# A change to a kernel

A Trainium2 kernel in raw Bass. Each change is traced through the code before it is run; then its result is given, and at the end why.

## The inputs

From the reference program:

~~~python
kernel_name = 'mk_adj_ffn_d1_adj_r2_e019e5'
_drawn_inputs = setup_inputs
def setup_inputs(seed: int=0):
    np.random.seed(seed)
    _w = jnp.asarray
    def _rec_inputs():
        import jax
        import jax.numpy as jnp
        _gk = jax.random.key(seed)
        x = -0.0005207 + 1.001 * jax.random.normal(jax.random.fold_in(_gk, 1), (8192, 128), jnp.float32)
        _a = jax.random.bernoulli(jax.random.fold_in(_gk, 2), 0.000488281, (8192, 8192))
        _a = jnp.logical_or(_a, jnp.swapaxes(_a, -1, -2))
        _a = jnp.logical_or(_a, jnp.eye(8192, dtype=bool))
        _af = _a.astype(jnp.float32)
        _af = _af * jax.random.uniform(jax.random.fold_in(_gk, 3), (8192, 8192), jnp.float32, 0.05, 1)
        adj = _af
        return (x, adj)
    x, adj = _rec_inputs()
    def _L0_gnn_setup():
        import jax, jax.numpy as jnp
        import numpy as np
        N = 4096
        F_IN = 128
        F_OUT = 128
        key = jax.random.key(seed)
        k1, k2, k3 = jax.random.split(key, 3)
        H = jax.random.normal(k1, (N, F_IN), dtype=jnp.float32)
        A_tilde = jax.random.uniform(k2, (N, N), dtype=jnp.float32)
        limit = np.sqrt(6.0 / (F_IN + F_OUT)).astype(np.float32)
        W = jax.random.uniform(k3, (F_IN, F_OUT), dtype=jnp.float32, minval=-limit, maxval=limit)
        return {'H': H, 'A_tilde': A_tilde, 'W': W}
    _L0_gnn_all = _L0_gnn_setup()
    _L0_gnn_in = {k: v for k, v in _L0_gnn_all.items() if k in ('W',)}
    del _L0_gnn_all
    def _L0_ffn_setup():
        import jax, jax.numpy as jnp
        import numpy as np
        B, K, D = (256, 16, 128)
        E = 32
        H = int(D * 0.25)
        key = jax.random.key(seed)
        ks = jax.random.split(key, 7)
        d_rs = D ** (-0.5)
        h_rs = H ** (-0.5)
        x = jax.random.normal(ks[0], (B, K, D), dtype=jnp.float32)
        router_w = jax.random.uniform(ks[1], (E, D), jnp.float32, -d_rs, d_rs)
        router_b = jax.random.uniform(ks[2], (E,), jnp.float32, -d_rs, d_rs)
        W1 = jax.random.uniform(ks[3], (E, D, H), jnp.float32, -h_rs, h_rs)
        b1 = jax.random.uniform(ks[4], (E, H), jnp.float32, -h_rs, h_rs)
        W2 = jax.random.uniform(ks[5], (E, H, D), jnp.float32, -d_rs, d_rs)
        b2 = jax.random.uniform(ks[6], (E, D), jnp.float32, -d_rs, d_rs)
        return {'x': x, 'router_w': router_w, 'router_b': router_b, 'W1': W1, 'b1': b1, 'W2': W2, 'b2': b2}
    _L0_ffn_all = _L0_ffn_setup()
    _L0_ffn_in = {k: v for k, v in _L0_ffn_all.items() if k in ('router_w', 'router_b', 'W1', 'b1', 'W2', 'b2')}
    del _L0_ffn_all
    return {'x': x, 'adj': adj, 'L0_gnn_W': _L0_gnn_in['W'], 'L0_ffn_router_w': _L0_ffn_in['router_w'], 'L0_ffn_router_b': _L0_ffn_in['router_b'], 'L0_ffn_W1': _L0_ffn_in['W1'], 'L0_ffn_b1': _L0_ffn_in['b1'], 'L0_ffn_W2': _L0_ffn_in['W2'], 'L0_ffn_b2': _L0_ffn_in['b2']}
def setup_inputs(seed=0):
    import zlib
    import numpy as np
    out = dict(_drawn_inputs(seed))
    spreads = {}
    factors = {'L0_ffn_b1': 4.286}
    for name, (base, spread) in spreads.items():
        noise = np.random.default_rng([zlib.crc32(name.encode()), seed]).standard_normal(out[name].shape)
        drawn = base * np.exp(spread * noise) if base else spread * noise
        out[name] = jnp.asarray(drawn.astype(out[name].dtype))
    for name, factor in factors.items():
        out[name] = (out[name] * factor).astype(out[name].dtype)
    return out
~~~

## The kernel

This version passes the check below. Parts that the changes do not touch are left out, as marked.

~~~python
from contextlib import ExitStack
import concourse.bass as bass
from concourse import mybir
def gnn_ffn_kernel(nc, x, adj, adj_t, pack, gnn_w, router_w, router_b, w1, b1, w2, b2, out):
    F32, BF16, U32, I32 = mybir.dt.float32, mybir.dt.bfloat16, mybir.dt.uint32, mybir.dt.int32
    ALU, ACT, AX = mybir.AluOpType, mybir.ActivationFunctionType, mybir.AxisListType
    N, D = x.shape
    E, _, HID = w1.shape
    P = 128
    SQ = 32
    A = B = P // SQ
    G = A * B
    ROWS = G * SQ
    STRIPS = N // ROWS
    TQ = 4
    QS = STRIPS // TQ
    HB = B // 2
# ... lines 18 to 21 left out
    EC = P // HID
    SLICES = E // EC
    EPS = 1e-5
    RAW = 3
    SLOTS = 21
# ... lines 27 to 38 stand in the diff
    order2 = [s for s in reversed(range(STRIPS)) if not kept(s, STRIPS - 1)]
    def pieces_of(n):
# ... lines 41 to 58 left out
    place = {p: i for i, (p, _) in enumerate(phase1)}
# ... lines 60 to 71 left out
    before, n = {}, 0
# ... lines 73 to 95 left out
    ffn = [s for s in range(STRIPS) if s not in order2] + order2
    ready = [done_2[s] - 1 - N1 if s in order2 else 0 for s in ffn]
    end = len(phase2) - 1
    QUARTERS = 4
    steps_at = {}
    def step(i, *what):
        steps_at.setdefault(i, []).append(what)
    at = -8
    for n in range(NR):
        at = max(ready[n], at + 8)
        step(at, "message", n)
# ... lines 107 to 117 stand in the diff
        step(at + 7, "choose", n)
# ... lines 119 to 130 stand in the diff
    step(at + 5, "route", m)
    step(at + 7, "choose", m)
# ... lines 133 to 148 stand in the diff
            return ctx.enter_context(nc.sbuf_tensor(name, shape, dt))
        def sem(name):
            return ctx.enter_context(nc.semaphore(name))
        raw = sb("raw", [P, RAW, HG, CW])
        turned = sb("turned", [P, SLOTS, HB, ROWS])
        g = sb("g", [P, STRIPS, B, D])
        prod = sb("prod", [P, STRIPS, ROWS])
# ... lines 156 to 158 left out
        ident = sb("ident", [P, P])
# ... lines 160 to 166 left out
        b1_t = sb("b1_t", [P, SLICES])
        b2_sum = sb("b2_sum", [3 * E, D], BF16)
        xs = sb("xs", [P, 2, B, D])
        stats = sb("stats", [P, B, 6])
        mv = sb("mv", [P, B, 2])
        rstd = sb("rstd", [P, 2, B])
# ... lines 173 to 178 stand in the diff
        w2_sb = spare(1, 0, SLICES * D).rearrange("p (c d) -> p c d", c=SLICES)
# ... lines 180 to 189 stand in the diff
        b2_part = spare(6, B * D + 2 * D, 3 * D // 2).bitcast(BF16)[0:3 * E, :]\
            .rearrange("p (k d) -> p k d", k=3)
        which = spare(7, 0, B * P)
        count = spare(7, B * P, B * E).rearrange("p (b e) -> p b e", b=B)
        ident_b = spare(7, B * P + B * E, P // 2).bitcast(BF16)
        number = spare(7, B * P + B * E + P // 2, P // 2).bitcast(BF16)[0:E, :]
# ... lines 196 to 198 left out
        def slot(p):
            kind, k, _ = slot_of[p]
# ... lines 201 to 209 left out
        raw_flat = raw[:, :, :, :].rearrange("p k g c -> p (k g c)")
        cut = [0]
        def room(size):
# ... lines 213 to 227 stand in the diff
            cut2[0] += size
# ... lines 229 to 248 stand in the diff
        po = banks[6]
        pm = banks[7]
        rt, rz, ro = banks[2], banks[3], banks[4]
# ... lines 252 to 286 left out
        f_relu = sem("f_relu")
# ... lines 288 to 299 stand in the diff
        tile_in = [sem(f"tile_in{i}") for i in range(TILE_RING)]
        r_turned = sem("r_turned")
        r_t = sem("r_t")
        r_z = sem("r_z")
        r_hid = sem("r_hid")
# ... lines 305 to 313 stand in the diff
        @block.sync
        def _(sp):
            for n, (s, u, q) in enumerate(chunks1):
                if n >= RAW:
                    m = n - RAW
                    if pieces_of(m):
                        sp.wait_ge(piece_turned, landed[pieces_of(m)[-1]] + 1)
                    if summed_upto[m]:
                        sp.wait_ge(raw_summed, summed_upto[m])
                    sp.wait_ge(raw_by_act, act_upto[m])
                sp.dma_start(raw[:, n % RAW, :, :], adj[s, u, q]).then_inc(raw_in[n % RAW], 16)
            def load_piece(p):
                s, t, h = p
                if slot_free[p] > 0:
                    sp.wait_ge(piece_used, slot_free[p])
                sp.dma_start(slot(p), adj_t[s, t, h]).then_inc(piece_in[slot_of[p][1]], 16)
            def load_weights(k):
                if k == 0:
                    sp.wait_ge(f_tile_experts, 1)
                if k >= RING:
                    sp.wait_ge(r_o, k - RING + 1)
                _, experts_of = nc.values_load_multi_w_load_instructions(
                    tile_expert[0:1, TG * k:TG * k + TG], engines=[mybir.EngineType.SP], min_val=0, max_val=E - 1)
                for j, e in enumerate(experts_of):
                    sp.dma_start(weights[(TG * k + j) % WEIGHTS],
                                 pack[bass.ds(e, 1)].rearrange("o p f -> (o p) f")).then_inc(weights_in[k % RING], 16)
# ... lines 340 to 350 stand in the diff
                if i == FIRST_GROUP + AHEAD:
# ... lines 352 to 361 stand in the diff
            pool.memset(quads[:, :, :], 0.0).then_inc(const_pool, 1)
            pool.memset(eps[:, :], EPS).then_inc(const_pool, 1)
            pool.wait_ge(const_pool, 3)
            pool.affine_select(out=ident[:, :], in_=ident[:, :], compare_op=ALU.not_equal, fill=1.0, base=0,
                               pattern=[[-1, P]], channel_multiplier=1).then_inc(const_pool, 1)
            for a in range(A):
                pool.affine_select(out=quads[:, :, :], in_=quads[:, :, :], compare_op=ALU.not_equal, fill=1.0,
                                   base=-SQ * a, pattern=[[0, A], [-1, SQ]], channel_multiplier=1)\
                    .then_inc(const_pool, 1)
                pool.wait_ge(const_pool, 5 + a)
            def load_x(k, s):
                if 2 <= k < STRIPS + 2:
                    pool.wait_ge(g_ready, 2 * (k - 1))
# ... lines 375 to 382 stand in the diff
                pool.dma_start(b2_sb[E * k:E * k + E, :], b2).then_inc(b2_in, 16)
            pool.dma_start(w1_sb, w1.rearrange("e d h -> d e h")).then_inc(experts_in, 16)
            pool.dma_start(w2_sb, w2.rearrange("(c e) h d -> (e h) c d", e=EC)).then_inc(experts_in, 16)
            pool.iota(count, pattern=[[0, B], [1, E]], base=-E, channel_multiplier=0,
                      allow_small_or_imprecise_dtypes=True).then_inc(experts_set, 1)
            pool.tensor_copy(ident_b, ident[:, :]).then_inc(experts_set, 1)
            pool.iota(which[0:E, 0:P], pattern=[[0, P]], base=0, channel_multiplier=1,
                      allow_small_or_imprecise_dtypes=True).then_inc(experts_set, 1)
            for e in range(EC):
                pool.wait_ge(experts_set, 3 + e)
                pool.iota(member[HID * e:HID * e + HID, :], pattern=[[EC, SLICES]], base=e, channel_multiplier=0,
                          allow_small_or_imprecise_dtypes=True).then_inc(experts_set, 1)
# ... lines 395 to 449 stand in the diff
            act.dma_start(rw_nat[:, :], router_w).then_inc(const_dma, 16)
            act.dma_start(b1_nat[:, :], b1.rearrange("(c e) h -> c (e h)", e=EC)).then_inc(const_dma, 16)
            act.dma_start(rb[:, :], router_b.rearrange("(o e) -> o e", o=1).broadcast_to((P, E)))\
# ... lines 453 to 461 left out
            def save(s):
                act.wait_ge(piece_used, done_1[s])
                nc.scalar.activation(prod[:, s, :], open_1[s % BANKS1][:, :], ACT.Copy).then_inc(prod_saved, 1)
# ... lines 465 to 472 left out
            for n, (s, u, q) in enumerate(chunks1):
# ... lines 474 to 489 left out
                if n == 2:
                    act.wait_ge(const_turned, 1)
                    nc.scalar.activation(rw_t[:, :], pm[:, 0:E], ACT.Copy)
                    nc.scalar.activation(b1_t[:, :], pm[:, E:E + SLICES], ACT.Copy).then_inc(const_kept, 1)
# ... lines 494 to 498 left out
                save(r)
# ... lines 500 to 507 stand in the diff
                ins.then_inc(f_msg, 1)
                norm_root_(STRIPS + n)
            def flip(n):
                act.wait_ge(f_y_turned, n + 1)
                nc.scalar.activation(y_t[n % 2], pm[:, :], ACT.Copy).then_inc(f_y_t, 1)
            def choose(n):
                act.wait_ge(f_hot_turned, n - NR + 1)
                nc.scalar.activation(hot_t[n % 2], pm[0:3 * E, :], ACT.Copy).then_inc(f_hot, 1)
            def group(k):
# ... lines 517 to 523 stand in the diff
                        w = weights[(TG * (k - 1) + j) % WEIGHTS]
# ... lines 525 to 534 stand in the diff
                    if n > NR:
                        act.wait_ge(f_hid, SLICES * (n - NR))
                    nc.scalar.activation(which, pm[:, :], ACT.Copy).then_inc(f_which, 1)
# ... lines 538 to 557 left out
        def _(dve):
            links = [0]
            def chain(ins):
                links[0] += 1
                ins.then_inc(dve_chain, 1)
                dve.wait_ge(dve_chain, links[0])
# ... lines 564 to 586 left out
            def finish_sums(s, u):
                mine = slice(HB * u, HB * u + HB)
# ... lines 589 to 591 left out
                nc.vector.tensor_tensor(g[:, s, mine, :], xs[:, s % 2, mine, :],
                                        rowscale[:, s, mine].unsqueeze(2).broadcast_to((P, HB, D)),
                                        ALU.mult).then_inc(g_ready, 1)
# ... lines 595 to 604 left out
            for n, (s, u, q) in enumerate(chunks1):
                dve.wait_ge(raw_in[n % RAW], CHUNK_IN * (n // RAW + 1))
                if act_groups[n] < HG:
                    nc.vector.tensor_reduce(part[:, s % 2, u, act_groups[n]:HG, q], raw[:, n % RAW, act_groups[n]:HG, :],
                                            AX.X, ALU.add).then_inc(raw_summed, 1)
# ... lines 610 to 618 left out
            def merge(s):
                dve.wait_ge(piece_used, done_2[s])
                dve.wait_ge(prod_saved, STRIPS)
                nc.vector.tensor_tensor(prod[:, s, :], open_2[s % BANKS2][:, :], prod[:, s, :], ALU.add)\
                    .then_inc(prod_saved, 1)
            def message(n):
                k = STRIPS + n
# ... lines 626 to 633 stand in the diff
            def route(n):
                def wide(v):
# ... lines 636 to 642 stand in the diff
                chain(nc.vector.tensor_reduce(best[:, :], logit[:, :, :], AX.X, ALU.max))
                chain(nc.vector.tensor_tensor(hit[:, :, :], logit[:, :, :], wide(best[:, :]), ALU.is_equal))
# ... lines 645 to 651 stand in the diff
                    dve.wait_ge(f_hot_turned, n - NR)
                nc.vector.tensor_tensor(onehot, count[:, :, :].unsqueeze(2).broadcast_to((P, B, 3, E)),
                                        first[:, :].unsqueeze(2).unsqueeze(3).broadcast_to((P, B, 3, E)),
# ... lines 655 to 692 stand in the diff
                    if k >= 2:
                        dve.wait_ge(r_z, k - 1)
                    nc.vector.tensor_copy(y_tile_t[k % 2], rt[:, :]).then_inc(r_t, 1)
                if k >= 2:
# ... lines 697 to 708 stand in the diff
                    k = SLICES * (n - NR) + c
                    dve.wait_ge(f_relu, k + 1)
                    nc.vector.scalar_tensor_tensor(hid[k % 3], which, member[:, c:c + 1], hid[k % 3],
                                                   ALU.is_equal, ALU.mult).then_inc(f_hid, 1)
            def emit(n):
                dve.wait_ge(f_o_part, SLICES * (n - NR + 1))
                nc.vector.scalar_tensor_tensor(x1[:, n % 2, :, :], po[:, :].rearrange("p (b f) -> p b f", b=B), 0.0,
                                               x1[:, n % 2, :, :], ALU.max, ALU.add).then_inc(f_res, 1)
            for i in range(TAIL):
# ... lines 718 to 721 left out
                for what, *n in steps_at.get(i, []):
                    if what == "message":
                        message(*n)
                    elif what == "route":
                        route(*n)
                    elif what == "experts":
                        experts(*n)
                    elif what == "emit":
# ... lines 730 to 741 stand in the diff
            pe.wait_ge(const_dma, 16 * CONST_DMAS)
            nc.tensor.transpose(pm[:, 0:E], rw_nat[:, :], ident[0:E, 0:E])
            nc.tensor.transpose(pm[:, E:E + SLICES], b1_nat[:, :], ident[0:SLICES, 0:SLICES])\
# ... lines 745 to 796 left out
            def message(n):
                s = ffn[n]
                pe.wait_ge(prod_saved, saved_2.get(s, STRIPS))
                if 1 <= n <= NR:
                    pe.wait_ge(f_ranked, n)
# ... lines 802 to 819 left out
            def choose(n):
                pe.wait_ge(f_onehot, n + 1)
                for b in range(B):
                    ins = nc.tensor.matmul(pm[0:3 * E, b * P:b * P + P], onehot[:, b, :, :], ident_b,
                                           start=True, stop=True)
# ... lines 825 to 831 stand in the diff
                                     hot[:, b, :].unsqueeze(1).broadcast_to((P, B - 1 - b, E)),
                                     start=False, stop=False, skip_group_check=True)
                for b in range(B):
# ... lines 835 to 840 stand in the diff
                if k < GROUPS:
                    pe.wait_ge(tile_in[k % TILE_RING], 16 * (k // TILE_RING + 1))
# ... lines 843 to 850 stand in the diff
                    pe.wait_ge(weights_in[k1 % RING], 16 * TG * (k1 // RING + 1))
# ... lines 852 to 854 left out
                    for j in range(TG):
                        ins = nc.tensor.matmul(rz[0:HID, P * j:P * j + P], weights_of(k1, j)[:, 0:HID],
                                               y_tile_t[k1 % 2][:, P * j:P * j + P], start=True, stop=True)
                    ins.then_inc(r_z, 1)
                if 0 <= k - 2 < GROUPS:
                    k2 = k - 2
# ... lines 861 to 867 stand in the diff
                                               weights_of(k2, j)[0:HID + 1, HID:HID + D], start=True, stop=True)
                    ins.then_inc(r_o, 1)
            def experts(n, quarter):
                def hidden(c):
# ... lines 872 to 876 left out
                    if n == STRIPS - 2 and c < 2:
                        pe.wait_ge(r_res, GROUPS)
# ... lines 879 to 881 left out
                def output(c):
                    k = SLICES * (n - NR) + c
                    if c == 0:
                        if n == NR:
                            pe.wait_ge(b2_split, 1)
                        else:
                            pe.wait_ge(f_res, n - NR)
# ... lines 889 to 910 left out
            for i in range(TAIL):
                if i < len(phase2):
                    multiply(phase2[i])
                for what, *n in steps_at.get(i, []):
# ... lines 915 to 918 left out
                    elif what == "route":
                        route(*n)
                    elif what == "choose":
                        choose(*n)
                    elif what == "experts":
# ... lines 924 to 929 stand in the diff
        "L0_ffn_b2"]
def kernel(**inputs):
# ... lines 932 to 937 left out
    first = adj.reshape(16, 4, 32, 2, 2, 4, 4, 4, 32, 4).transpose(0, 3, 5, 7, 2, 4, 1, 9, 6, 8)
# ... lines 939 to 957 left out
~~~

## The check

Each version is built for the chip and then run in the instruction-level simulator with its race detector on. The run must end, and the outputs must be finite and agree with the reference within bounds. A version can fail by a data race, a semaphore race, a deadlock, NaN or inf, wrong values, a read of memory that it has not written, or a refusal by the build. The simulator fills memory that was never written with NaN and refuses most reads of bytes that still belong to an earlier tile. The race detector takes semaphore waits and drains, with what follows from them, as order. Queue order serves between TensorE's matmuls and transposes, except in the row-tile case below; on another engine it does not order a compute instruction's write after an earlier compute instruction's read, whatever the distance. It also counts as data races, when nothing orders them, two engines on one PSUM bank and 32-partition quadrant, reads included; two matmuls from different row tiles of one tiling mode into one bank and quadrant; and two Pool instructions in which different Q7 cores both read or both write the same 16 partitions, the cores being counted from each operand's start partition. A wait on an engine's compute instruction covers its earlier compute instructions. Most reads of SBUF or PSUM bytes last written under another tensor's name are refused, padding included.

## Change 1, to the kernel above

~~~diff
--- before.py
+++ after.py
@@ -27,12 +27,14 @@
     SLOTS2 = 10
     BANKS1, BANKS2 = 6, 2
     LATE = 2
-    NR = 12
+    NR = 14
     BLOCKS = NR * B
     TILES = BLOCKS + E - 1
     TG = 4
     GROUPS = -(-TILES // TG)
     PACKED = HID + D + 1
+    WIDE = 2 * D + 1
+    NOWHERE = 1 << 20
     def kept(s, t):
         return t <= s + KEEP[s]
     chunks1 = [(s, u, q) for s in range(STRIPS) for u in range(2) for q in reversed(range(QS))]
@@ -107,11 +109,11 @@
         step(at + 4, "flip", n)
         step(at + 5, "route", n)
         step(at + 7, "rank", n)
-    step(at + 7, "place")
-    PLACED = at + 7
-    at += 15
+        step(at + 9, "mark", n)
+    PLACED = at + 9
+    FIRST_GROUP = PLACED + 9
     for n in range(NR, STRIPS - 2):
-        at = max(ready[n], at)
+        at = max(ready[n], PLACED + 1)
         step(at, "message", n)
         step(at + 4, "flip", n)
         step(at + 5, "route", n)
@@ -119,12 +121,11 @@
         for c in range(QUARTERS):
             step(at + 8, "experts", n, c)
         step(at + 9, "emit", n)
-        at += 9
-    FIRST_GROUP = at + 1
+        FIRST_GROUP = max(FIRST_GROUP, at + 10)
     for k in range(GROUPS + 2):
-        step(min(end - 1, FIRST_GROUP + k // 2), "group", k)
+        step(min(end - 1, FIRST_GROUP + k), "group", k)
     m, n = STRIPS - 2, STRIPS - 1
-    at = max(ready[m], FIRST_GROUP + GROUPS // 2 + 1)
+    at = max(ready[m], FIRST_GROUP) + 1
     assert at + 7 < end
     step(at, "message", m)
     step(at + 4, "flip", m)
@@ -133,16 +134,14 @@
     steps_at.setdefault(end, []).extend([
         ("experts", m, 0), ("message", n), ("experts", m, 1), ("flip", n), ("experts", m, 2),
         ("route", n), ("experts", m, 3), ("choose", n), ("emit", m)])
-    adds = {0: range(0, 4), 1: range(4, 7), 3: range(7, 9)}
     for c in range(QUARTERS):
-        steps_at[end] += [("experts", n, c)] + [("add", k) for k in adds.get(c, ())]
-    steps_at[end] += [("emit", n)] + [("add", k) for k in range(9, NR)]
+        steps_at[end] += [("experts", n, c)]
+    steps_at[end] += [("emit", n)]
     TAIL = end + 1
     x_v = x.rearrange("(s p b) f -> s p b f", s=STRIPS, b=B)
     out_v = out.rearrange("(s p b) f -> s p b f", s=STRIPS, b=B)
-    y_rows = nc.dram_tensor("y_rows", (GROUPS * TG * P, D), F32, kind="Internal").ap()
-    z_rows = nc.dram_tensor("z_rows", (GROUPS * TG * P, D), F32, kind="Internal").ap()
-    y_rows_v, z_rows_v = (v.rearrange("(g k p) f -> g p k f", k=TG, p=P) for v in (y_rows, z_rows))
+    sorted_rows = nc.dram_tensor("sorted_rows", (GROUPS * TG * P, WIDE), F32, kind="Internal").ap()
+    sorted_v = sorted_rows.rearrange("(g k p) f -> g p k f", k=TG, p=P)
     ctx = ExitStack()
     with ctx:
         def sb(name, shape, dt=F32):
@@ -173,6 +172,7 @@
         best = sb("best", [P, B])
         first = sb("first", [P, B])
         discard = sb("discard", [P, 2, CW], BF16)
+        no_row = sb("no_row", [P, WIDE])
         def spare(k, at, size):
             return turned[:, SLOTS - 8 + k, :, :].rearrange("p b r -> p (b r)")[:, at:at + size]
         w1_sb = spare(0, 0, E * HID).rearrange("p (e h) -> p e h", e=E)
@@ -180,10 +180,10 @@
         hid = [spare(2, 0, B * P), spare(2, B * P, B * P), spare(6, B * D, B * P)]
         x1 = spare(3, 0, 2 * B * D).rearrange("p (k b d) -> p k b d", k=2, b=B)
         def x1_of(n):
-            return prod[:, ffn[n], :].rearrange("p (b d) -> p b d", b=B) if n < NR else x1[:, n % 2, :, :]
+            return row_of(n)[:, :, D:2 * D] if n < NR else x1[:, n % 2, :, :]
         y = spare(6, 0, B * D).rearrange("p (b d) -> p b d", b=B)
         def y_of(n):
-            return y_all[n].rearrange("p (b d) -> p b d", b=B) if n < NR else y
+            return row_of(n)[:, :, 0:D] if n < NR else y
         hot_t = [spare(5, k * B * P // 2, B * P // 2).bitcast(BF16)[0:3 * E, :] for k in range(2)]
         logit, hit = (spare(4, B * P + k * B * E, B * E).rearrange("p (b e) -> p b e", b=B) for k in range(2))
         b2_sb, b2_rest = (spare(6, B * D + k * D, D)[0:3 * E, :] for k in range(2))
@@ -213,15 +213,20 @@
             cut[0] += size
             assert cut[0] <= RAW * HG * CW
             return raw_flat[:, cut[0] - size:cut[0]]
-        y_all = [room(B * D) for _ in range(NR)]
+        ROW_RING = 3
+        row = [room(B * WIDE).rearrange("p (b f) -> p b f", b=B) for _ in range(ROW_RING)]
+        def row_of(n):
+            return row[n % ROW_RING]
         hid_r = [room(TG * P) for _ in range(2)]
         RING = 7
         WEIGHTS = RING * TG
-        weights_at = cut[0]
         weights = [room(PACKED + 3)[:, 0:PACKED] for _ in range(WEIGHTS)]
-        TILE_RING, RES_RING = 4, 4
-        y_tile, res, y_tile_t = y_all[0:TILE_RING], y_all[TILE_RING:TILE_RING + RES_RING], y_all[8:10]
-        scratch = raw_flat[:, weights_at:cut[0]]
+        RES_RING = 7
+        res = [room(TG * D) for _ in range(RES_RING)]
+        TILE_RING = 5
+        prod_flat = prod[:, STRIPS - 11:STRIPS, :].rearrange("p s r -> p (s r)")
+        tile = [prod_flat[:, TG * WIDE * k:TG * WIDE * k + TG * WIDE].rearrange("p (k f) -> p k f", k=TG)
+                for k in range(TILE_RING)]
         cut2 = [SLOTS2 * HB * ROWS]
         turned_flat = turned[:, :, :, :].rearrange("p k b r -> p (k b r)")
         def room2(size):
@@ -229,20 +234,24 @@
             assert cut2[0] <= (SLOTS - 8) * HB * ROWS
             return turned_flat[:, cut2[0] - size:cut2[0]]
         y_t = [room2(B * P), spare(4, 0, B * P)]
-        onehot_all = room2(BLOCKS * E // 2).bitcast(BF16).rearrange("p (n b e) -> p n b e", n=NR, b=B)
+        y_tile_t = [room2(TG * P) for _ in range(2)]
+        onehot_r = [room2(B * E // 2).bitcast(BF16).rearrange("p (b e) -> p b e", b=B) for _ in range(2)]
         lower = room2(P // 2).bitcast(BF16)
         ones = room2(P // 2).bitcast(BF16)
-        upto = room2(E * E // 2).bitcast(BF16).rearrange("p (e f) -> p e f", e=E)
-        full = room2(BLOCKS)
-        tile_no = room2(GROUPS * TG)
-        rank_all = room2(BLOCKS)
-        chosen = room2(BLOCKS)
+        one = room2(E)
+        steps = room2(TG)
+        tile_row = room2(GROUPS * TG)
+        opens_tile = room2(B * GROUPS * TG // 2).bitcast(BF16).rearrange("p (b k) -> p b k", b=B)
+        expert_no = room2(B).bitcast(BF16)[:, 0:B]
+        rank_row = room2(B)
         pos = room2(BLOCKS).bitcast(U32)
-        run = room2(E)
-        taken, last_tile, base = room2(E), room2(E), room2(E)
-        ranks = room2(B * E).rearrange("p (b e) -> p b e", b=B)
-        tile_e = room2(GROUPS * TG)
+        run, upto = [room2(E) for _ in range(2)], [room2(E) for _ in range(2)]
+        held, behind = room2(E), room2(E)
+        over, more, base, jump, gap, start, change = (room2(E) for _ in range(7))
+        wants = room2(E * TG).rearrange("p (e k) -> p e k", e=E)
+        ranks, late = (spare(4, B * P + (2 + k) * B * E, B * E).rearrange("p (b e) -> p b e", b=B) for k in range(2))
         tile_expert = room2(GROUPS * TG).bitcast(I32)
+        out_row = room2(GROUPS * TG).bitcast(U32)
         banks = [ctx.enter_context(nc.psum_tensor(f"bank{i}", [P, 512], F32)) for i in range(8)]
         open_1, open_2 = banks[0:4] + banks[6:8], banks[0:2]
         pz = banks[4:6]
@@ -288,12 +297,15 @@
         f_hid = sem("f_hid")
         f_o_part = sem("f_o_part")
         f_res = sem("f_res")
-        stored = [sem(f"stored{i}") for i in range(2)]
+        stored = sem("stored")
         sort_set = sem("sort_set")
         zeroed = sem("zeroed")
         f_rank_made = sem("f_rank_made")
         f_ranked = sem("f_ranked")
         f_placed = sem("f_placed")
+        f_marked = sem("f_marked")
+        f_tiles_counted = sem("f_tiles_counted")
+        f_numbered = sem("f_numbered")
         f_tile_experts = sem("f_tile_experts")
         rows_sorted = sem("rows_sorted")
         weights_in = [sem(f"weights_in{i}") for i in range(RING)]
@@ -305,9 +317,6 @@
         r_o = sem("r_o")
         r_res = sem("r_res")
         res_out = [sem(f"res_out{i}") for i in range(RES_RING)]
-        rows_back = [sem(f"rows_back{n}") for n in range(NR)]
-        f_added = sem("f_added")
-        stored_r = sem("stored_r")
         CONST_DMAS = 4
         CHUNK_IN = 16
         block = ctx.enter_context(nc.Block())
@@ -340,11 +349,11 @@
             def load_first_tiles():
                 sp.wait_ge(rows_sorted, 16 * BLOCKS)
                 for k in range(TILE_RING):
-                    sp.dma_start(y_tile[k].rearrange("p (k f) -> p k f", k=TG), y_rows_v[k]).then_inc(tile_in[k], 16)
+                    sp.dma_start(tile[k], sorted_v[k]).then_inc(tile_in[k], 16)
             AHEAD = 6
             loads_at = {}
             for k in range(GROUPS):
-                at = PLACED + 10 + 2 * k if k < RING else FIRST_GROUP + AHEAD + (k - RING + 2) // 2
+                at = PLACED + 9 + 2 * k if k < RING else max(PLACED + 9 + 2 * RING, FIRST_GROUP + AHEAD + k - RING + 2)
                 loads_at.setdefault(min(at, end), []).append(k)
             for i, p in enumerate(phase2):
                 load_piece(p)
@@ -352,10 +361,10 @@
                     load_first_tiles()
                 for k in loads_at.get(i, []):
                     load_weights(k)
-            for n in range(NR):
-                sp.wait_ge(f_added, n + 1)
-                sp.dma_start(out_v[ffn[n]], prod[:, ffn[n], :].rearrange("p (b f) -> p b f", b=B)).then_inc(stored_r, 16)
-            sp.wait_ge(stored_r, 16 * NR)
+            for n in range(NR, STRIPS):
+                sp.wait_ge(f_res, n - NR + 1)
+                sp.dma_start(out_v[ffn[n]], x1[:, n % 2, :, :]).then_inc(stored, 16)
+            sp.wait_ge(stored, 16 * (STRIPS - NR))
         @block.gpsimd
         def _(pool):
             pool.memset(ident[:, :], 0.0).then_inc(const_pool, 1)
@@ -375,8 +384,17 @@
                 elif k >= 2:
                     pool.wait_ge(f_y, k - 1 - STRIPS)
                 pool.dma_start(xs[:, k % 2, :, :], x_v[s]).then_inc(x_in[k % 2], 16)
+            pool.memset(no_row[:, 0:2 * D], 0.0).then_inc(sort_set, 1)
+            pool.memset(no_row[:, 2 * D:WIDE].bitcast(I32), NOWHERE).then_inc(sort_set, 1)
+            pool.wait_ge(sort_set, 2)
+            FILL_FROM, FILL = 11, 5
             for s in range(STRIPS):
                 load_x(s, s)
+                if s >= FILL_FROM:
+                    for k in range(FILL * (s - FILL_FROM), min(GROUPS, FILL * (s - FILL_FROM + 1))):
+                        pool.dma_start(sorted_v[k], no_row[:, :].unsqueeze(1).broadcast_to((P, TG, WIDE)))\
+                            .then_inc(zeroed, 16)
+            assert FILL * (STRIPS - FILL_FROM) >= GROUPS
             load_x(STRIPS, ffn[0])
             pool.wait_ge(piece_used, N1)
             for k in range(3):
@@ -395,55 +413,45 @@
             pool.wait_ge(experts_set, 3 + EC)
             pool.tensor_copy(number, which[0:E, 0:P]).then_inc(experts_set, 1)
             load_x(STRIPS + 1, ffn[1])
-            zeros = y_all[NR - 1]
             pool.wait_ge(raw_by_act, act_upto[-1])
-            pool.memset(zeros, 0.0).then_inc(sort_set, 1)
             pool.memset(lower, 1.0).then_inc(sort_set, 1)
             pool.memset(ones, 1.0).then_inc(sort_set, 1)
-            pool.memset(upto, 1.0).then_inc(sort_set, 1)
-            pool.memset(run, 0.0).then_inc(sort_set, 1)
-            pool.iota(full, pattern=[[P, BLOCKS]], base=0, channel_multiplier=0,
+            pool.memset(one, 1.0).then_inc(sort_set, 1)
+            for v in (run[0], held, behind):
+                pool.memset(v, 0.0).then_inc(sort_set, 1)
+            pool.iota(steps, pattern=[[P, TG]], base=0, channel_multiplier=0,
                       allow_small_or_imprecise_dtypes=True).then_inc(sort_set, 1)
-            pool.iota(tile_no, pattern=[[1, GROUPS * TG]], base=0, channel_multiplier=0,
+            pool.iota(tile_row, pattern=[[P, GROUPS * TG]], base=0, channel_multiplier=0,
                       allow_small_or_imprecise_dtypes=True).then_inc(sort_set, 1)
-            pool.wait_ge(sort_set, 7)
+            pool.wait_ge(sort_set, 10)
             pool.affine_select(out=lower, in_=lower, compare_op=ALU.is_gt, fill=0.0, base=0,
                                pattern=[[1, P]], channel_multiplier=-1).then_inc(sort_set, 1)
-            pool.affine_select(out=upto, in_=upto, compare_op=ALU.is_ge, fill=0.0, base=0,
-                               pattern=[[1, E], [-1, E]], channel_multiplier=0).then_inc(sort_set, 1)
-            for n in range(1, NR + 1):
-                load_x(STRIPS + n + 1, ffn[n + 1])
-                for k in range(4 * (n - 1), min(GROUPS, 4 * n)):
-                    pool.dma_start(y_rows_v[k], zeros.rearrange("p (k f) -> p k f", k=TG)).then_inc(zeroed, 16)
             pool.wait_ge(zeroed, 16 * GROUPS)
-            pool.wait_ge(f_placed, 1)
-            for j in range(BLOCKS):
-                n, b = j // B, j % B
-                pool.indirect_dma_start(out=y_rows, out_offset=bass.IndirectOffsetOnAxis(ap=pos[:, j:j + 1], axis=0),
-                                        in_=y_all[n][:, D * b:D * b + D], in_offset=None).then_inc(rows_sorted, 16)
-                if j == BLOCKS // 2:
-                    load_x(STRIPS + NR + 2, ffn[NR + 2])
-            def store(n):
-                pool.wait_ge(f_res, n - NR + 1)
-                pool.dma_start(out_v[ffn[n]], x1[:, n % 2, :, :]).then_inc(stored[n % 2], 16)
-            load_x(STRIPS + NR + 3, ffn[NR + 3])
+            for n in range(NR):
+                if n + 2 < STRIPS:
+                    load_x(STRIPS + n + 2, ffn[n + 2])
+                if n >= ROW_RING:
+                    pool.wait_ge(rows_sorted, 16 * B * (n - ROW_RING + 1))
+                pool.iota(row_of(n)[:, :, 2 * D:WIDE].bitcast(I32), pattern=[[1, B], [1, 1]], base=ROWS * ffn[n],
+                          channel_multiplier=B).then_inc(f_numbered, 1)
+                pool.wait_ge(f_numbered, n + 1)
+                pool.wait_ge(f_placed, n + 1)
+                for b in range(B):
+                    j = B * n + b
+                    pool.indirect_dma_start(out=sorted_rows,
+                                            out_offset=bass.IndirectOffsetOnAxis(ap=pos[:, j:j + 1], axis=0),
+                                            in_=row_of(n)[:, b, :], in_offset=None).then_inc(rows_sorted, 16)
             for n in range(NR, STRIPS - 2):
-                store(n)
+                load_x(STRIPS + n + 2, ffn[n + 2])
             for k in range(GROUPS):
                 pool.wait_ge(r_res, k + 1)
-                pool.dma_start(z_rows_v[k], res[k % RES_RING].rearrange("p (k f) -> p k f", k=TG))\
-                    .then_inc(res_out[k % RES_RING], 16)
+                for j in range(TG):
+                    pool.indirect_dma_start(out=out, in_offset=None, in_=res[k % RES_RING][:, D * j:D * j + D],
+                                            out_offset=bass.IndirectOffsetOnAxis(
+                                                ap=out_row[:, TG * k + j:TG * k + j + 1], axis=0),
+                                            bounds_check=N - 1, oob_is_err=False).then_inc(res_out[k % RES_RING], 16)
             for i in range(RES_RING):
-                pool.wait_ge(res_out[i], 16 * len(range(i, GROUPS, RES_RING)))
-            for j in range(BLOCKS):
-                n, b = j // B, j % B
-                pool.indirect_dma_start(out=y_all[n][:, D * b:D * b + D], out_offset=None, in_=z_rows,
-                                        in_offset=bass.IndirectOffsetOnAxis(ap=pos[:, j:j + 1], axis=0))\
-                    .then_inc(rows_back[n], 16)
-            for n in range(STRIPS - 2, STRIPS):
-                store(n)
-            for i in range(2):
-                pool.wait_ge(stored[i], (STRIPS - NR) // 2 * 16)
+                pool.wait_ge(res_out[i], 16 * TG * len(range(i, GROUPS, RES_RING)))
         @block.scalar
         def _(act):
             act.dma_start(w_sb[:, :], gnn_w).then_inc(const_dma, 16)
@@ -500,8 +508,10 @@
             def message(n):
                 s = ffn[n]
                 act.wait_ge(f_prod_w, n + 1)
+                if ROW_RING <= n < NR:
+                    act.wait_ge(rows_sorted, 16 * B * (n - ROW_RING + 1))
                 if n >= NR + 2:
-                    act.wait_ge(stored[n % 2], (n - NR) // 2 * 16)
+                    act.wait_ge(stored, 16 * (n - NR - 1))
                 for b in range(B):
                     ins = nc.scalar.activation(x1_of(n)[:, b, :], pm[:, b * D:b * D + D], ACT.Relu,
                                                scale=rowscale[:, s, b:b + 1])
@@ -517,7 +527,7 @@
                 if 0 <= k - 1 < GROUPS:
                     act.wait_ge(r_z, k)
                     if k == 1:
-                        act.wait_ge(f_tile_experts, 2)
+                        act.wait_ge(f_tile_experts, 1)
                     if k - 1 >= 2:
                         act.wait_ge(r_o, k - 2)
                     for j in range(TG):
@@ -525,10 +535,9 @@
                         ins = nc.scalar.activation(hid_r[(k - 1) % 2][0:HID, P * j:P * j + P],
                                                    rz[0:HID, P * j:P * j + P], ACT.Relu, bias=w[0:HID, HID + D:PACKED])
                     ins.then_inc(r_hid, 1)
-                if k + TILE_RING < GROUPS:
-                    act.wait_ge(r_turned, k + 1)
-                    act.dma_start(y_tile[k % TILE_RING].rearrange("p (k f) -> p k f", k=TG), y_rows_v[k + TILE_RING])\
-                        .then_inc(tile_in[k % TILE_RING], 16)
+                if TILE_RING <= k + 2 < GROUPS:
+                    act.wait_ge(r_res, k + 2 - TILE_RING + 1)
+                    act.dma_start(tile[(k + 2) % TILE_RING], sorted_v[k + 2]).then_inc(tile_in[(k + 2) % TILE_RING], 16)
             def experts(n, quarter):
                 if quarter == 0:
                     act.wait_ge(f_which_made, n - NR + 1)
@@ -626,8 +635,6 @@
                 dve.wait_ge(x_in[k % 2], 16 * (k // 2 + 1))
                 dve.wait_ge(f_msg, n + 1)
                 chain(nc.vector.tensor_tensor(x1_of(n), xs[:, k % 2, :, :], x1_of(n), ALU.add))
-                if n == NR - 1:
-                    dve.wait_ge(zeroed, 16 * GROUPS)
                 if n > NR:
                     dve.wait_ge(f_y_turned, n)
                 layer_norm(k, x1_of(n), y_of(n), f_y)
@@ -636,7 +643,7 @@
                     return v.unsqueeze(2).broadcast_to((P, B, E))
                 if n == 0:
                     dve.wait_ge(experts_set, 4 + EC)
-                    dve.wait_ge(sort_set, 9)
+                    dve.wait_ge(sort_set, 11)
                 dve.wait_ge(f_logits, n + 1)
                 chain(nc.vector.tensor_tensor(logit[:, :, :], pm[:, 0:B * E].rearrange("p (b e) -> p b e", b=B),
                                               rb[:, :].unsqueeze(1).broadcast_to((P, B, E)), ALU.add))
@@ -645,7 +652,7 @@
                 chain(nc.vector.tensor_tensor(hit[:, :, :], hit[:, :, :], count[:, :, :], ALU.mult))
                 chain(nc.vector.tensor_reduce(first[:, :], hit[:, :, :], AX.X, ALU.min))
                 if n < NR:
-                    nc.vector.tensor_tensor(onehot_all[:, n, :, :], count[:, :, :], wide(first[:, :]), ALU.is_equal)\
+                    nc.vector.tensor_tensor(onehot_r[n % 2], count[:, :, :], wide(first[:, :]), ALU.is_equal)\
                         .then_inc(f_onehot, 1)
                     return
                 if n > NR:
@@ -655,38 +662,48 @@
                                         ALU.is_equal)\
                     .then_inc(f_onehot, 1)
             def rank(n):
+                def wide(v):
+                    return v.unsqueeze(1).broadcast_to((P, B, E))
+                in_strip = pm[:, 0:B * E].rearrange("p (b e) -> p b e", b=B)
+                before, now = run[n % 2], run[(n + 1) % 2]
                 dve.wait_ge(f_rank_made, n + 1)
-                chain(nc.vector.tensor_tensor(ranks, pm[:, 0:B * E].rearrange("p (b e) -> p b e", b=B),
-                                              run.unsqueeze(1).broadcast_to((P, B, E)), ALU.add))
-                chain(nc.vector.tensor_tensor(run, run, pm[:, B * E:B * E + E], ALU.add))
-                chain(nc.vector.tensor_tensor(ranks, ranks, onehot_all[:, n, :, :], ALU.mult))
-                nc.vector.tensor_reduce(rank_all[:, B * n:B * n + B], ranks, AX.X, ALU.add).then_inc(f_ranked, 1)
-            def place_rows():
-                dve.wait_ge(f_ranked, NR)
-                full_e = scratch[:, 0:E * BLOCKS].rearrange("p (e k) -> p e k", e=E)
-                chain(nc.vector.tensor_tensor(full_e, run.unsqueeze(2).broadcast_to((P, E, BLOCKS)),
-                                              full.unsqueeze(1).broadcast_to((P, E, BLOCKS)), ALU.is_gt))
-                chain(nc.vector.tensor_reduce(taken, full_e, AX.X, ALU.add))
-                upto_e = scratch[:, 0:E * E].rearrange("p (e f) -> p e f", e=E)
-                chain(nc.vector.tensor_tensor(upto_e, upto, taken.unsqueeze(1).broadcast_to((P, E, E)), ALU.mult))
-                chain(nc.vector.tensor_reduce(last_tile, upto_e, AX.X, ALU.add))
-                chain(nc.vector.tensor_tensor(base, last_tile, taken, ALU.subtract))
-                mine = scratch[:, 0:BLOCKS * E].rearrange("p (n b e) -> p n b e", n=NR, b=B)
-                chain(nc.vector.tensor_tensor(mine, onehot_all,
-                                              base.unsqueeze(1).unsqueeze(1).broadcast_to((P, NR, B, E)), ALU.mult))
-                chain(nc.vector.tensor_reduce(chosen, mine.rearrange("p n b e -> p (n b) e"), AX.X, ALU.add))
-                nc.vector.scalar_tensor_tensor(pos, chosen, float(P), rank_all, ALU.mult, ALU.add)\
-                    .then_inc(f_placed, 1)
-                before_e = scratch[0:1, 0:GROUPS * TG * E].rearrange("p (k e) -> p k e", e=E)
-                chain(nc.vector.tensor_tensor(before_e,
-                                              last_tile[0:1, :].unsqueeze(1).broadcast_to((1, GROUPS * TG, E)),
-                                              tile_no[0:1, :].unsqueeze(2).broadcast_to((1, GROUPS * TG, E)), ALU.is_le))
-                chain(nc.vector.tensor_reduce(tile_e[0:1, :], before_e, AX.X, ALU.add))
-                nc.vector.tensor_scalar(tile_expert[0:1, :], tile_e[0:1, :], float(E - 1), None, ALU.min)\
-                    .then_inc(f_tile_experts, 1)
-                for k in range(2):
-                    ins = nc.vector.memset(hid_r[k][HID:HID + 1, :], 1.0)
-                ins.then_inc(f_tile_experts, 1)
+                if n > 0:
+                    dve.wait_ge(f_tiles_counted, n)
+                chain(nc.vector.tensor_tensor(now, before, pm[:, B * E:B * E + E], ALU.add))
+                chain(nc.vector.tensor_tensor(over, now, held, ALU.subtract))
+                chain(nc.vector.tensor_tensor(wants, over.unsqueeze(2).broadcast_to((P, E, TG)),
+                                              steps.unsqueeze(1).broadcast_to((P, E, TG)), ALU.is_gt))
+                chain(nc.vector.tensor_reduce(more, wants, AX.X, ALU.add))
+                chain(nc.vector.tensor_tensor_scan(upto[n % 2], one, more, 0.0 if n == 0 else upto[(n + 1) % 2][:, E - 1:E],
+                                                   ALU.mult, ALU.add))
+                chain(nc.vector.tensor_tensor(base, upto[n % 2], more, ALU.subtract))
+                chain(nc.vector.tensor_tensor(gap, held, before, ALU.subtract))
+                chain(nc.vector.scalar_tensor_tensor(jump, base, float(P), behind, ALU.mult, ALU.subtract))
+                chain(nc.vector.tensor_tensor(start, behind, gap, ALU.subtract))
+                chain(nc.vector.tensor_tensor(late, in_strip, wide(gap), ALU.is_ge))
+                chain(nc.vector.tensor_tensor(late, late, wide(jump), ALU.mult))
+                ins = nc.vector.tensor_tensor(ranks, in_strip, wide(start), ALU.add)
+                ins.then_inc(f_ranked, 1)
+                dve.wait_ge(f_ranked, n + 1)
+                chain(nc.vector.tensor_tensor(ranks, ranks, late, ALU.add))
+                chain(nc.vector.tensor_tensor(ranks, ranks, onehot_r[n % 2], ALU.mult))
+                chain(nc.vector.tensor_reduce(rank_row, ranks, AX.X, ALU.add))
+                nc.vector.tensor_copy(pos[:, B * n:B * n + B], rank_row).then_inc(f_placed, 1)
+                nc.vector.tensor_scalar(expert_no, first[:, :], float(E), None, ALU.add)
+                nc.vector.tensor_tensor(opens_tile, rank_row.unsqueeze(2).broadcast_to((P, B, GROUPS * TG)),
+                                        tile_row.unsqueeze(1).broadcast_to((P, B, GROUPS * TG)), ALU.is_equal)\
+                    .then_inc(f_marked, 1)
+                chain(nc.vector.scalar_tensor_tensor(held, more, float(P), held, ALU.mult, ALU.add))
+                chain(nc.vector.scalar_tensor_tensor(change, upto[n % 2], float(P), behind, ALU.mult, ALU.subtract))
+                chain(nc.vector.scalar_tensor_tensor(change, more, 0.0, change, ALU.is_gt, ALU.mult))
+                chain(nc.vector.tensor_tensor(behind, behind, change, ALU.add))
+            def mark(n):
+                if n == 0:
+                    for k in range(2):
+                        nc.vector.memset(hid_r[k][HID:HID + 1, :], 1.0)
+                if n == NR - 1:
+                    dve.wait_ge(f_tiles_counted, NR)
+                    nc.vector.tensor_copy(tile_expert[0:1, :], rz[0:1, 0:GROUPS * TG]).then_inc(f_tile_experts, 1)
             def group(k):
                 if k < GROUPS:
                     dve.wait_ge(r_turned, k + 1)
@@ -697,12 +714,13 @@
                     k -= 2
                     dve.wait_ge(r_o, k + 1)
                     if k >= RES_RING:
-                        dve.wait_ge(res_out[k % RES_RING], 16 * (k // RES_RING))
-                    nc.vector.tensor_copy(res[k % RES_RING], ro[:, :]).then_inc(r_res, 1)
-            def add(n):
-                dve.wait_ge(rows_back[n], 16 * B)
-                nc.vector.scalar_tensor_tensor(x1_of(n), y_all[n].rearrange("p (b f) -> p b f", b=B), 0.0, x1_of(n),
-                                               ALU.max, ALU.add).then_inc(f_added, 1)
+                        dve.wait_ge(res_out[k % RES_RING], 16 * TG * (k // RES_RING))
+                    nc.vector.tensor_copy(out_row[:, TG * k:TG * k + TG],
+                                          tile[k % TILE_RING][:, :, 2 * D:WIDE].bitcast(U32).rearrange("p k o -> p (k o)"))
+                    nc.vector.scalar_tensor_tensor(res[k % RES_RING].rearrange("p (k f) -> p k f", k=TG),
+                                                   ro[:, :].rearrange("p (k f) -> p k f", k=TG), 0.0,
+                                                   tile[k % TILE_RING][:, :, D:2 * D], ALU.max, ALU.add)\
+                        .then_inc(r_res, 1)
             def experts(n, quarter):
                 dve.wait_ge(f_which, n - NR + 1)
                 for c in range(2 * quarter, 2 * quarter + 2):
@@ -730,12 +748,10 @@
                         emit(*n)
                     elif what == "rank":
                         rank(*n)
-                    elif what == "place":
-                        place_rows()
+                    elif what == "mark":
+                        mark(*n)
                     elif what == "group":
                         group(*n)
-                    elif what == "add":
-                        add(*n)
         @block.tensor
         def _(pe):
             pe.wait_ge(const_pool, 8)
@@ -825,7 +841,7 @@
                 ins.then_inc(f_hot_turned, 1)
             def rank(n):
                 pe.wait_ge(f_onehot, n + 1)
-                hot = onehot_all[:, n, :, :]
+                hot = onehot_r[n % 2]
                 nc.tensor.matmul(pm[:, 0:B * E], lower, hot, start=True, stop=False, skip_group_check=True)
                 for b in range(B - 1):
                     nc.tensor.matmul(pm[:, E * (b + 1):B * E], ones,
@@ -835,6 +851,12 @@
                     ins = nc.tensor.matmul(pm[:, B * E:B * E + E], ones, hot[:, b, :],
                                            start=False, stop=(b == B - 1), skip_group_check=True)
                 ins.then_inc(f_rank_made, 1)
+            def mark(n):
+                pe.wait_ge(f_marked, n + 1)
+                for b in range(B):
+                    ins = nc.tensor.matmul(rz[0:1, 0:GROUPS * TG], expert_no[:, b:b + 1], opens_tile[:, b, :],
+                                           start=(n == 0 and b == 0), stop=(n == NR - 1 and b == B - 1))
+                ins.then_inc(f_tiles_counted, 1)
             def group(k):
                 def weights_of(k, j):
                     return weights[(TG * k + j) % WEIGHTS]
@@ -843,8 +865,7 @@
                     if k >= 1:
                         pe.wait_ge(r_t, k)
                     for j in range(TG):
-                        ins = nc.tensor.transpose(rt[:, P * j:P * j + P], y_tile[k % TILE_RING][:, D * j:D * j + D],
-                                                  ident[:, :])
+                        ins = nc.tensor.transpose(rt[:, P * j:P * j + P], tile[k % TILE_RING][:, j, 0:D], ident[:, :])
                     ins.then_inc(r_turned, 1)
                 if 0 <= k - 1 < GROUPS:
                     k1 = k - 1
@@ -861,7 +882,7 @@
                     pe.wait_ge(r_hid, k2 + 1)
                     if k2 >= 1:
                         pe.wait_ge(r_res, k2)
-                    if k2 == 0:
+                    if k2 == 0 and STRIPS - 2 > NR:
                         pe.wait_ge(f_relu, SLICES * (STRIPS - 2 - NR))
                     for j in range(TG):
                         ins = nc.tensor.matmul(ro[:, D * j:D * j + D], hid_r[k2 % 2][0:HID + 1, P * j:P * j + P],
@@ -924,6 +945,8 @@
                         experts(*n)
                     elif what == "rank":
                         rank(*n)
+                    elif what == "mark":
+                        mark(*n)
                     elif what == "group":
                         group(*n)
 _INS = ["x", "adj", "L0_gnn_W", "L0_ffn_router_w", "L0_ffn_router_b", "L0_ffn_W1", "L0_ffn_b1", "L0_ffn_W2",
~~~

### Trace

1. The diff, hunk by hunk.
- Constants: `NR` goes 12→14, so `BLOCKS`=56, `TILES`=87, `GROUPS`=22. `WIDE`=257 and `NOWHERE` are new.
- Schedule: "place" and "add" go. "mark" arrives at `at + 9`, and groups run one per step.
- DRAM: one `sorted_rows` of 11264×257 replaces `y_rows` and `z_rows`.
- SBUF: `no_row`, a 3-slot `row` ring in `raw`, `res` ring 7, `tile` ring 5 inside `prod`, and new small buffers in `turned`.
- Semaphores: `stored` becomes a single one; `f_marked`, `f_tiles_counted` and `f_numbered` are new.
- SP stores the last strips. Pool fills, numbers, scatters each strip, and scatters results into `out`.
- ACT gets a `rows_sorted` wait and moved tile loads.
- DVE gets an incremental `rank`, a `mark`, and a fused residual in `group`.
- PE gets `mark` into `rz`, and transposes from `tile`.

2. Do the carved regions fit? The transpose in `kernel` leaves 4096 floats per partition per chunk, so `raw` holds 12288. Row takes 3·4·257=3084, `hid_r` 1024, weights 28·164=4592, `res` 7·512=3584, for a total of 12284. It fits by four floats. `turned` has 13312−10240=3072 floats of room, and the list from `y_t` to `out_row` sums to 2876. `tile` needs 5·4·257=5140 of 11·512=5632. `ranks` and `late` end at 512+4·128=1024 of `spare(4)`. All fit. `no_row` adds 1028 bytes; other allocations are left out, so the SBUF total cannot be formed.

3. Does `sort_set` count right? Two `no_row` memsets, then `lower`, `ones`, `one` (5), `run[0]`, `held`, `behind` (8), `steps`, `tile_row` (10), and the `lower` select (11). Pool waits for 10 before the select, and DVE waits for 11. Both agree, and these are the buffers `rank(0)` reads first. `upto[1]` is not read at n=0, since 0.0 is passed.

4. Is the incremental placement arithmetic right? Take an expert with 100 rows in strip 0: `over`=100, `more`=1, `base` its new tile, `gap`=0, `jump`=128·base, `start`=0; row r lands at 128·base+r. Afterwards `held`=128 and `behind`=128·(base+1). With 50 more rows in strip 1, `over`=22, `more`=1, `gap`=28; r<28 lands at `behind`−28+r, and r≥28 at 128·base+(r−28). That is correct. `change` is gated by `more`>0. A strip adds at most 512, covered by four steps. At most 87 tiles are opened, against 88.

5. Does `rz` give the expert of each tile? `expert_no` is `first`+32 and `opens_tile` marks row 128k, so each opened tile receives one e. `start` is set only at n=0, b=0. `rz` is bank 3; the printed phase 2 users of bank 3 are groups, whose first `rz` write waits for weights, and SP loads those after `f_tile_experts`. The DVE copy of `rz` precedes that increment. `opens_tile` is rewritten only after `dve.wait_ge(f_tiles_counted, n)`. No fault appears here.

6. Could `pm` be rewritten under `rank`? Its last reader is the `ranks` add that carries `f_ranked`, and `late` is chained before it. PE's `message` waits `f_ranked, n` for 1≤n≤14. Closed.

7. Group rings. At ACT group k=3, tile 5 goes into slot 0 after `r_res`≥1, and tile 0's last reader is the residual op carrying that increment. `res_out[k % 7]`: DVE waits 16·4·(k//7) before refilling slot k%7, and Pool issues the next four scatters on that semaphore only after `r_res`. Only one set of four is therefore outstanding per semaphore. The `out_row` copy precedes the `r_res` instruction on the same engine and is covered by it.

8. `tile` overlies `prod` strips 5 to 15. Loads wait `rows_sorted, 16 * BLOCKS`, all 56 scatters, hence after message 13. The strips remaining are the last of `ffn`, from the low end of `order2`, which is built `reversed`; with `KEEP` left out these appear to be 1 and 0. SP's loads run under the total count, so no partial count is involved there.

9. `stored`: the waits in `message` need n≥16, which never occurs. SP waits for 32, the total of two DMAs. Closed.

10. The row ring. Pool for n≥3 does `pool.wait_ge(rows_sorted, 16 * B * (n - ROW_RING + 1))`, then `iota` writes slot n%3; ACT's `message` has the same wait and overwrites the slot. At n=3 the value is 64, meant as "strip 0's four scatters have landed". Which scatters have been issued when Pool waits? The loop has issued strips 0, 1 and 2: twelve DMAs, up to 192 increments, all on `rows_sorted`, with no intervening wait for their completion at n=0, 1 or 2. The waits in between are `f_numbered`, `f_placed` and `f_y`, which are compute signals.

11. Does anything make the first 64 increments belong to strip 0? The Trainium skill's DMA page states that the 16 engines finish independently, and that two in-flight DMAs sharing one semaphore can satisfy a wait for the earlier one with the later one's increments; it asks for one semaphore per in-flight slot. Strip 1's or 2's early completions can therefore bring the count to 64 with a strip 0 scatter still reading `row[0]`. At n=6 the value is 256 with 24 DMAs (384) issued; at n=13 it is 704 with 52 DMAs (832) issued. The ambiguity exists at every n from 3 to 13, on ACT.

12. Does another chain order it? `iota` at n=3 also follows `load_x` with `f_y`, which depends on DVE's message n and hence on ACT's own wait at the same ambiguous value. No line orders ACT's wait at n=3 after strip 0's scatters. The consequent overwrite of `row_of(0)` while DMA reads it follows from the same wait.

13. Progress: SP blocks on `f_tile_experts` after loading piece PLACED+9, while `mark` needs steps up to PLACED, already loaded. Weights 6 at PLACED+21 need a slot freed near PLACED+11 with ten slots, before its use at PLACED+16. First tiles at PLACED+15 are similar. No cycle is seen. Whether `assert at + 7 < end` holds depends on lines left out.

14. Weighing. Placement, banks and rings close; `out` scatters and SP stores touch different rows. The remaining fault is `rows_sorted`, partially waited while later scatters increment it, on every schedule from n=3. The forecast is a semaphore race, with the row-slot data race as its consequence. The reservation is whether the detector takes one Pool queue's DMA completions as ordered; the Trainium skill says they are not.

Verdict before the run: it fails with a semaphore race (chance of passing: 29 in 100).

### Result

The version failed with a semaphore race.

~~~text
SemaphoreRace: Activation (I-5043) waits for semaphore $161 rows_sorted >= 64, which can be met by Pool (I-2234) (incremented it to 16), Pool (I-2237) (incremented it to 32), Pool (I-2240) (incremented it to 48), Pool (I-2243) (incremented it to 64) and also by Pool (I-2254) (incremented it to 96), Pool (I-2257) (incremented it to 112), Pool (I-2260) (incremented it to 128), Pool (I-2268) (incremented it to 144): on hardware the wait may pass after either.
~~~

## Trying a fix

Steps 10 and 11 already found this fault: the Activation wait for 64 is `message(3)`; the increments to 16, 32, 48 and 64 are strip 0's four scatters, and those to 96, 112, 128 and 144 belong to later scatters on the shared `rows_sorted`. Each row slot needs its own count.

~~~diff
--- before.py
+++ after.py
@@ -308,5 +308,5 @@
         f_numbered = sem("f_numbered")
         f_tile_experts = sem("f_tile_experts")
-        rows_sorted = sem("rows_sorted")
+        rows_sorted = [sem(f"rows_sorted{i}") for i in range(ROW_RING)]
         weights_in = [sem(f"weights_in{i}") for i in range(RING)]
         tile_in = [sem(f"tile_in{i}") for i in range(TILE_RING)]
@@ -348,5 +348,6 @@
                                  pack[bass.ds(e, 1)].rearrange("o p f -> (o p) f")).then_inc(weights_in[k % RING], 16)
             def load_first_tiles():
-                sp.wait_ge(rows_sorted, 16 * BLOCKS)
+                for i in range(ROW_RING):
+                    sp.wait_ge(rows_sorted[i], 16 * B * len(range(i, NR, ROW_RING)))
                 for k in range(TILE_RING):
                     sp.dma_start(tile[k], sorted_v[k]).then_inc(tile_in[k], 16)
@@ -432,5 +433,5 @@
                     load_x(STRIPS + n + 2, ffn[n + 2])
                 if n >= ROW_RING:
-                    pool.wait_ge(rows_sorted, 16 * B * (n - ROW_RING + 1))
+                    pool.wait_ge(rows_sorted[n % ROW_RING], 16 * B * (n // ROW_RING))
                 pool.iota(row_of(n)[:, :, 2 * D:WIDE].bitcast(I32), pattern=[[1, B], [1, 1]], base=ROWS * ffn[n],
                           channel_multiplier=B).then_inc(f_numbered, 1)
@@ -441,5 +442,6 @@
                     pool.indirect_dma_start(out=sorted_rows,
                                             out_offset=bass.IndirectOffsetOnAxis(ap=pos[:, j:j + 1], axis=0),
-                                            in_=row_of(n)[:, b, :], in_offset=None).then_inc(rows_sorted, 16)
+                                            in_=row_of(n)[:, b, :], in_offset=None)\
+                        .then_inc(rows_sorted[n % ROW_RING], 16)
             for n in range(NR, STRIPS - 2):
                 load_x(STRIPS + n + 2, ffn[n + 2])
@@ -510,5 +512,5 @@
                 act.wait_ge(f_prod_w, n + 1)
                 if ROW_RING <= n < NR:
-                    act.wait_ge(rows_sorted, 16 * B * (n - ROW_RING + 1))
+                    act.wait_ge(rows_sorted[n % ROW_RING], 16 * B * (n // ROW_RING))
                 if n >= NR + 2:
                     act.wait_ge(stored, 16 * (n - NR - 1))
~~~

Before strip n, slot n % 3 has received exactly 64 * (n // 3) increments. Its next scatters follow Pool's wait on that full count and `f_placed`, which follows ACT's wait. SP waits for totals 320, 320 and 256, together 896, which is all 56 scatters. Two more semaphores are needed. The risks are a left-out use of `rows_sorted` and a second fault in the tile or result path that the first message hid; the printed waits there close. Chance of passing: 80 in 100.

The patched version passed the check.

The pass confirms the five hunks together, in the check and not on a chip. The patch cures the fault: strip n's increments on its slot's semaphore follow the waits that free the slot. SP's three waits still cover all 56 scatters. The ring keeps its three slots; the cost is two more semaphores. The Pool hunk was not tested apart from the ACT hunk. No other printed place needs mending.

## Why change 1 failed

The deciding rule comes from the message and from the Trainium skill's DMA page: two DMAs in flight on one semaphore can satisfy a wait meant for the earlier one.

A chip could be harmed: the page reports stale data on trn2 from such a shared semaphore in one test program, and here a slot could be overwritten while still being read (not run). The original kernel gave each strip its own `y_all[n]` and waited only for the full `16 * BLOCKS`.

The trace in hindsight. The forecast before the run was right. Steps 10 and 11 decided it, and for ACT's wait they hold. Recounted: 704 of 832 at n=13, `turned` 2876 of 3072, `raw` 12284 of 12288 and `sort_set` 11 all agree. The message confirms the ACT wait; Pool's wait in step 10 has the same form but is not named. Step 14's doubt about the detector is settled for this wait: the increments of one Pool queue's scatters on the shared `rows_sorted` are not taken as ordered. Step 8 (`KEEP`), step 2's SBUF total and step 13's slots and assert rested on left-out lines; the patched version's pass covers them for the check.

To carry over. When a change turns per-item buffers into a ring read by DMAs, check each partial wait on a DMA semaphore that earlier waits do not already cover: every increment that it does not count must be ordered after the wait or after the increments that it counts. One semaphore per slot is one way to get this, where a slot's next DMAs are issued only after the waits that free it.
